# A change to a kernel

A Trainium2 kernel in raw Bass. Each change is traced through the code before it is run; then its result is given, and at the end why.

## The inputs

From the reference program:

~~~python
kernel_name = 'mk_gnn_resnorm_d2_gnn_r8_b397a4'
~~~

The reference program's inputs, by name, type and shape:

~~~text
x: float32 [2500, 256]
src: int32 [80000]
dst: int32 [80000]
edge_attr_64: float32 [80000, 64]
edge_type_8: int32 [80000]
L0_gnn_basis: float32 [4, 256, 256]
L0_gnn_comp: float32 [8, 4]
L0_gnn_loop_weight: float32 [256, 256]
L0_gnn_bias_param: float32 [256]
L1_gnn_W1: float32 [320, 256]
L1_gnn_b1: float32 [256]
L1_gnn_W2: float32 [256, 256]
L1_gnn_b2: float32 [256]
L1_gnn_Wg: float32 [320, 256]
L1_gnn_bg: float32 [256]
L1_gnn_gamma: float32 [256]
L1_gnn_beta: float32 [256]
~~~

## The kernel

This version passes the check below. Parts that the changes do not touch are left out, as marked.

~~~python
from contextlib import ExitStack
import concourse.bass as bass
from concourse import mybir
F32 = mybir.dt.float32
F32R = mybir.dt.float32r
I32 = mybir.dt.int32
ALU = mybir.AluOpType
ACT = mybir.ActivationFunctionType
AX = mybir.AxisListType
P = 128
GROUP = 5
WIDE = 2
QUAD = 4
RING0 = 5
PERIOD = 25
NODES_PER = 4
DRAIN0 = 12
BEAT0 = 12
# ... lines 19 to 25 stand in the diff
    TILES = G * GROUP
    DE = edge_T.shape[0]
    NB, NR = basis.shape[0], comp.shape[0]
    C = D // P
    NT = N // NODE_TILE
    PAIRS = G // 2
    QUADS = G // QUAD
    PER = QUAD * GROUP // WIDE
    CHUNKS = -(-TILES // WIDE)
    NWIN = 2 * QUAD * -(-N // (2 * QUAD * WIN))
# ... lines 36 to 46 stand in the diff
            return ctx.enter_context(nc.sbuf_tensor(name, shape, dt))
        def sem(name):
            return ctx.enter_context(nc.semaphore(name))
        bank = [ctx.enter_context(nc.psum_tensor(f"bank{i}", [P, 512], F32)) for i in range(8)]
        ident = sb("ident", [P, P])
# ... lines 52 to 56 left out
        src_slot = sb("src_slot", [P, RING0, GROUP], I32)
# ... lines 58 to 72 left out
        we_hi = sb("we_hi", [P, 2 * D], F32R)
        we_lo = sb("we_lo", [P, 2 * D], F32R)
# ... lines 75 to 87 left out
        late = sb("late", [1, G])
# ... lines 89 to 91 left out
        with ctx0:
            def sb0(name, shape, dt=F32):
                return ctx0.enter_context(nc.sbuf_tensor(name, shape, dt))
            sumT0 = sb0("sumT0", [P, KB, NPAD])
            x_rows = sb0("x_rows", [P, RING0 * GROUP, D])
            hot = sb0("hot", [P, GROUP, WIN])
            type_hot = sb0("type_hot", [P, GROUP, NR])
            comp_prod = sb0("comp_prod", [P, GROUP, NB, NR])
            comp_e = sb0("comp_e", [P, GROUP, NB])
            x1_s = sb0("x1_s", [P, D])
            xb_s = sb0("xb_s", [P, D])
            with ExitStack() as ctx_i:
                iota_i = ctx_i.enter_context(nc.sbuf_tensor("iota_i", [P, NPAD], I32))
                dst_i = ctx_i.enter_context(nc.sbuf_tensor("dst_i", [P, TILES], I32))
                typ_i = ctx_i.enter_context(nc.sbuf_tensor("typ_i", [P, TILES], I32))
            whot = sb0("whot", [P, 3, GROUP, NB, WIN])
# ... lines 108 to 114 stand in the diff
        msg = sb("msg", [P, QUAD * GROUP, D])
        sum_rows = sb("sum_rows", [P, D])
        f_xb = sb("f_xb", [P, NT, D])
        f_sum = sb("f_sum", [P, C, NODE_TILE])
# ... lines 119 to 124 stand in the diff
        f_rstd = sb("f_rstd", [P, 2, 1])
        f_shift = sb("f_shift", [P, 2, 1])
        ident_set, iota_set, consts = sem("ident_set"), sem("iota_set"), sem("consts")
        edges_in, weights_in = sem("edges_in"), sem("weights_in")
        core_open, core_seeded = sem("core_open"), sem("core_seeded")
        pool_zeroed, floats_ready, iota_ready, rel_ready = (
            sem("pool_zeroed"), sem("floats_ready"), sem("iota_ready"), sem("rel_ready"))
        ext_ready, ext_turned, ext2_ready, span_ready, wide_ready, plan_wide, widest_ready, plan_ready = (
            sem("ext_ready"), sem("ext_turned"), sem("ext2_ready"), sem("span_ready"), sem("wide_ready"),
            sem("plan_wide"), sem("widest_ready"), sem("plan_ready"))
        sums_zero, comp_turned, split_w, w_hi = sem("sums_zero"), sem("comp_turned"), sem("split_w"), sem("w_hi")
        src0_in = [sem(f"src0_in{q}") for q in range(RING0)]
        x_in = [sem(f"x_in{q}") for q in range(RING0)]
        x_used = sem("x_used")
        type_hot_ready, comp_prod_ready, comp_e_ready = (
            sem("type_hot_ready"), sem("comp_prod_ready"), sem("comp_e_ready"))
        hot0_ready, whot_ready, sum0_ready, sum0_added, layer0_summed = (
            sem("hot0_ready"), sem("whot_ready"), sem("sum0_ready"), sem("sum0_added"), sem("layer0_summed"))
        late_ready, late_max_ready, late_flag_ready = sem("late_ready"), sem("late_max_ready"), sem("late_flag_ready")
        xT_in = sem("xT_in")
        staged, mixed, stats_ready, var_ready, std_ready, rstd_ready = (
            sem("staged"), sem("mixed"), sem("stats_ready"), sem("var_ready"), sem("std_ready"), sem("rstd_ready"))
        x1_ready, x1_turned, x1T_ready = sem("x1_ready"), sem("x1_turned"), sem("x1T_ready")
        table_mm, table_ready = sem("table_mm"), sem("table_ready")
        sum1_begun, table_out, xb_ready, xb_out = sem("sum1_begun"), sem("table_out"), sem("xb_ready"), sem("xb_out")
        src1_in = [sem(f"src1_in{q}") for q in range(QUAD)]
        edge_in = [sem(f"edge_in{q}") for q in range(2)]
        edge_hi, edge_split = sem("edge_hi"), sem("edge_split")
        row_in = [sem(f"row_in{q}") for q in range(QUAD * GROUP)]
        z_ready, pre_ready, gate_ready, turned = (
            sem("z_ready"), sem("pre_ready"), sem("gate_ready"), sem("turned"))
        hi_ready, lo_ready, core_ready, msg_ready = (
            sem("hi_ready"), sem("lo_ready"), sem("core_ready"), sem("msg_ready"))
        hot1_ready, sum1_ready, sum1_kept, sum1_turned, sum1_added, layer1_summed = (
            sem("hot1_ready"), sem("sum1_ready"), sem("sum1_kept"), sem("sum1_turned"), sem("sum1_added"),
            sem("layer1_summed"))
        xb_in = sem("xb_in")
        sum_staged, sum_turned, z_normed, gammas_in, r_ready = (
            sem(s) for s in ("sum_staged", "sum_turned", "z_normed", "gammas_in", "r_ready"))
# ... lines 164 to 169 stand in the diff
            return isinstance(v, int)
        def rounds(eng, ring, step):
            for q in range(ring):
                step(q, q, 0)
            with eng.Fori(1, G // ring) as i:
                for q in range(ring):
                    step(q, ring * i + q, i)
            for q in range(G % ring):
                step(q, G - G % ring + q, G // ring)
        def slot0(q):
            return (0, 1, 0, 1, 2)[q % RING0]
        def periods(eng, step):
            for u in range(PERIOD):
                step(u, 0)
            with eng.Fori(1, G // PERIOD) as i:
                for u in range(PERIOD):
                    step(u, i)
            for u in range(DRAIN0):
                step(u, G // PERIOD)
# ... lines 189 to 223 left out
        def beat_at(k, beat, when):
# ... lines 225 to 227 left out
            return beat if not static(beat) or 0 <= beat < QUADS - BEAT0 else None
        def chunk_at(k, i, lag):
            at = k - lag
            if static(i) and not 0 <= PER * i + at < CHUNKS:
                return None
            return PER * i + at, at % PER, i + at // PER
        def chunk_of(tile):
            return tile // WIDE
        def group_at(k, i, lag, tile):
            at = chunk_at(k, i, lag)
            for four in range(QUAD):
                if at and at[1] == chunk_of(four * GROUP + tile):
                    g = QUAD * at[2] + four
                    return None if static(g) and g >= G else (g, four, at[2])
            return None
        def quad_at(k, i, lag):
            if not (at := chunk_at(k, i, lag)):
                return None
            if at[1] == PER - 1:
                return at[2], QUAD
# ... lines 248 to 253 stand in the diff
            return ten * WIDE, slice(ten * WIDE, ten * WIDE + width_of(u))
        def edge_slots(ten):
            return ten * WIDE % (2 * GROUP)
        def msg_slots(u, ten):
            return slice(ten * WIDE, ten * WIDE + width_of(u))
        def row_count(ten, it):
            return 16 * (it + 1)
        def pre_turned(u, ten):
            return bank[ten % 2][:, :].rearrange("p (c e) -> p c e", c=C)[:, :, 0:width_of(u) * P]
        def by_edge(first, u, ten):
            return bank[first + ten % 2][:, 0:width_of(u) * D].rearrange("p (j d) -> p j d", d=D)
        def settle(eng):
            eng.sem_inc(passed, 1)
        def nodes(n):
            return bass.ds(n * NODE_TILE, NODE_TILE)
        block = ctx.enter_context(nc.Block())
        @block.sync
        def _(sp):
            sp.dma_start(dst_i[:, :], dst).then_inc(edges_in, 16)
            sp.dma_start(typ_i[:, :], etype).then_inc(edges_in, 16)
            sp.dma_start(comp_bc[:, :],
                         comp.rearrange("(o r) b -> o (r b)", o=1).to_broadcast([P, NR * NB])).then_inc(edges_in, 16)
            def load_src0(q, g, i):
# ... lines 277 to 309 stand in the diff
        def _(pool):
            pool.memset(ident[:, :], 0.0).then_inc(pool_zeroed, 1)
            pool.iota(iota_i[:, :], [[1, NPAD]], base=0, channel_multiplier=0).then_inc(iota_set, 1)
            pool.wait_ge(pool_zeroed, 1)
            pool.affine_select(out=ident[:, :], in_=ident[:, :], compare_op=ALU.not_equal, fill=1.0,
                               base=0, pattern=[[-1, P]], channel_multiplier=1).then_inc(ident_set, 1)
            def gather_x(q, g, i):
                pool.wait_ge(src0_in[q], 16 * (i + 1))
                if not (static(g) and g < RING0):
                    pool.wait_ge(x_used, g - (RING0 - 1))
                    settle(pool)
                for j in range(GROUP):
                    pool.indirect_dma_start(
                        out=x_rows[:, q * GROUP + j, :], out_offset=None, in_=x,
                        in_offset=bass.IndirectOffsetOnAxis(ap=src_slot[:, q, j:j + 1], axis=0)).then_inc(x_in[q], 16)
            rounds(pool, RING0, gather_x)
            pool.wait_ge(table_out, 16 * NT)
            def gather_rows(four, g, it):
                pool.wait_ge(src1_in[four], 16 * (it + 1))
                settle(pool)
                for j in range(GROUP):
                    at = four * GROUP + j
                    if at % WIDE == 0 and not (static(it) and it == 0):
                        pool.wait_ge(msg_ready, PER * it + at // WIDE - (PER - 1))
# ... lines 334 to 340 left out
        def _(act):
# ... lines 342 to 344 left out
            for k in range(2, KB):
                act.activation(sumT0[:, k, :], zero[:, 0:1].to_broadcast([P, NPAD]), ACT.Copy).then_inc(sums_zero, 1)
# ... lines 347 to 363 left out
            ]:
                act.dma_start(to, at).then_inc(weights_in, 16)
            for c in range(C):
                act.activation(sumT1[:, c, N:NPAD], zero[:, 0:1].to_broadcast([P, NPAD - N]), ACT.Copy).then_inc(sums_zero, 1)
            act.wait_ge(plan_ready, 2)
            widest = act.value_load(span_i[0:1, 0:1], min_val=0, max_val=N)
            T = NODE_TILE
            def begin(n):
                if not (static(n) and n == 0):
                    act.wait_ge(mixed, n)
                act.activation(stage[:, :, :], sumT0[:, :, nodes(n)], ACT.Copy).then_inc(staged, 1)
            def load_xT(n):
                act.dma_start(xT_s[:, :, :], xT[:, :, nodes(n)]).then_inc(xT_in, 16)
            def dense(n):
# ... lines 378 to 385 left out
                act.activation(x1T[:, :, :].rearrange("p c n -> p (c n)"), bank[1][:, 0:C * T],
                               ACT.Copy).then_inc(x1T_ready, 1)
            def store_table(n):
                act.wait_ge(xb_ready, n + 1)
                act.dma_start(xb_dram[nodes(n), :], xb_s[0:T, :]).then_inc(xb_out, 16)
# ... lines 391 to 393 left out
                act.activation(sumT1[:, :, nodes(n)], x1T[:, :, :], ACT.Copy).then_inc(sum1_begun, 1)
            load_xT(0)
            with act.If(widest < WIN):
                def tile(n, i, m):
                    dense(n)
                    if not (static(n) and n == NT - 1):
                        i, m = (i, m + 1) if m < NODES_PER - 1 else (i + 1, 0)
                        before = groups_before(n + 1, i, m)
                        act.wait_ge(sum0_added, min(before, G) if static(before) else before)
# ... lines 403 to 408 left out
                with act.Fori(1, NT // NODES_PER - 1) as i:
                    for m in range(NODES_PER):
                        tile(NODES_PER * i + m, i, m)
                for m in range(NODES_PER):
                    tile(NT - NODES_PER + m, NT // NODES_PER - 1, m)
            with act.Else():
# ... lines 415 to 418 left out
                with act.Fori(1, NT - 1) as n:
                    begin(n)
                    dense(n)
                    store_table(n)
                begin(NT - 1)
                dense(NT - 1)
# ... lines 425 to 434 stand in the diff
                if not (static(beat) and beat == 0):
                    act.wait_ge(sum_turned, beat)
                act.activation(f_sum[:, :, :], sumT1[:, :, nodes(beat)], ACT.Copy).then_inc(sum_staged, 1)
            def deviation(beat):
# ... lines 439 to 445 left out
            def norms(beat):
# ... lines 447 to 452 left out
                if not (static(beat) and beat == NT):
# ... lines 454 to 460 left out
            def layer1(windows):
                def keep(s, wide):
# ... lines 463 to 465 left out
                    act.activation(sum_rows[0:wide, :], bank[6][0:wide, 0:D], ACT.Copy).then_inc(sum1_kept, 1)
                def tick(k, i, beat):
                    if at := chunk_at(k, i, 0):
                        u, ten, _ = at
# ... lines 470 to 477 left out
                    if at := chunk_at(k, i, 0):
                        u, ten, _ = at
                        act.wait_ge(pre_ready, u + 1)
                        gates = rows[:, row_slots(u, ten)[1], D:2 * D]
                        act.activation(gates, gates, ACT.Sigmoid).then_inc(gate_ready, 1)
# ... lines 483 to 486 left out
                        act.activation(by_edge(4, u, ten), b2_bc[:, :].rearrange("p (o d) -> p o d", o=1).to_broadcast(
                            [P, width_of(u), D]), ACT.Copy).then_inc(core_seeded, 1)
# ... lines 489 to 498 left out
                    if windows == 1:
                        if (m := beat_at(k, beat, 9)) is not None:
                            act.wait_ge(sum1_added, QUAD * i)
# ... lines 502 to 528 left out
        def _(pe):
            pe.wait_ge(ident_set, 1)
            pe.wait_ge(ext_ready, 2)
            for s in range(2):
                pe.transpose(bank[s][0:G, 0:P], ext[:, s, 0:G], ident[:, :]).then_inc(ext_turned, 1)
            pe.wait_ge(wide_ready, 2)
            for s in range(2):
                pe.matmul(bank[2 + s][:, 0:G], ext_wide[0:G, s, :], ident[0:G, 0:G]).then_inc(plan_wide, 1)
            pe.wait_ge(plan_ready, 2)
            widest = pe.value_load(span_i[0:1, 0:1], min_val=0, max_val=N)
            T = NODE_TILE
            def mix_x(n):
# ... lines 541 to 549 left out
                for c in range(C):
                    pe.matmul(bank[0][0:T, 0:D], xT_s[:, c, :], loop_sb[:, c, :], start=False, stop=False)
            def mix_sums(n, half):
                if half == 0:
                    pe.wait_ge(staged, n + 1)
                for k in range(half * KB // 2, (half + 1) * KB // 2):
                    last = pe.matmul(bank[0][0:T, 0:D], stage[:, k, :], basis_sb[:, k, :], start=False,
                                     stop=(k == KB - 1))
                if half == 1:
                    last.then_inc(mixed, 1)
            def turn_x1(n):
# ... lines 561 to 563 left out
                for c in range(C):
                    last = pe.transpose(bank[1][:, c * T:(c + 1) * T], x1_s[0:T, c * P:(c + 1) * P], ident[0:T, 0:T])
                last.then_inc(x1_turned, 1)
            def table(n):
                pe.wait_ge(x1T_ready, n + 1)
                if not (static(n) and n == 0):
                    pe.wait_ge(table_ready, n)
# ... lines 571 to 576 stand in the diff
                    if not first:
                        pe.wait_ge(sum0_added, s - 1)
                    for c in range(C):
                        for j in range(GROUP):
                            last = pe.matmul(bank[5 + slot][:, c * NB * WIN:(c + 1) * NB * WIN],
# ... lines 582 to 584 left out
                    last.then_inc(sum0_ready, 1)
                def group(q, g, i):
                    pe.wait_ge(x_in[q], 16 * GROUP * (i + 1))
                    if windows == 1:
                        step(q, slot0(q), g, static(g) and g < 2)
                        return
                    first = static(g) and g == 0
                    settle(pe)
                    if first:
                        for w in range(2):
                            step(q, w, w, True)
                    with pe.Fori(1 if first else 0, windows // 2 - 1) as w:
                        for v in range(2):
                            step(q, v, g * windows + 2 * w + v, False)
# ... lines 599 to 604 stand in the diff
                                      (2, lambda n: mix_sums(n, 1)), (4, turn_x1), (5, table)):
                        if (n := node0_at(u, i, lag)) is not None:
                            work(n)
                def whole(n):
                    mix_x(n)
                    mix_sums(n, 0)
# ... lines 611 to 620 stand in the diff
            with pe.If(widest < WIN):
                layer0(1)
            with pe.Else():
                layer0(NWIN)
            pe.wait_ge(split_w, 4)
            def turn_sums(beat):
# ... lines 627 to 629 left out
                settle(pe)
                for c in range(C):
                    last = pe.transpose(bank[7][0:T, D + c * P:D + (c + 1) * P], f_sum[:, c, :], ident[:, :])
                last.then_inc(sum_turned, 1)
            def layer1(windows):
                def sums(s, groups, first_msg, hots):
# ... lines 636 to 638 left out
                    for j in range(GROUP):
                        for four in range(groups):
                            last = pe.matmul(bank[6][four * WIN:(four + 1) * WIN, 0:D], hot1[:, four, j, :],
                                             msg[:, first_msg(four) + j, :], start=(j == 0), stop=(j == GROUP - 1))
                    last.then_inc(sum1_ready, 1)
                def turn(s, wide):
                    pe.wait_ge(sum1_kept, s + 1)
                    if not (static(s) and s == 0):
                        pe.wait_ge(sum1_added, QUAD * s)
                    settle(pe)
                    for c in range(C):
                        last = pe.transpose(bank[7][:, c * P:c * P + wide], sum_rows[0:wide, c * P:(c + 1) * P],
                                            ident[0:wide, 0:wide])
                    last.then_inc(sum1_turned, 1)
                def edge_products(k, i, lag):
                    u, ten, _ = chunk_at(k, i, lag)
                    width = width_of(u)
                    if at := group_at(k, i, lag, 0):
                        pe.wait_ge(edge_split, 2 * (at[0] + 1))
                    if not (static(u) and u < 2):
                        pe.wait_ge(lo_ready, u - 1)
                        pe.wait_ge(pre_ready, u - 1)
                    at = edge_slots(ten)
                    pair = edge_r[:, :, :].rearrange("p q e -> p (q e)")
# ... lines 663 to 671 stand in the diff
                        last = pe.matmul(to, lhs, we_lo[:, D:2 * D], start=False, stop=True)
                    last.then_inc(z_ready, 1)
                def turn_rows(u, ten, it):
                    at, _ = row_slots(u, ten)
                    width = width_of(u)
                    for j in range(width):
                        pe.wait_ge(row_in[at + j], row_count(ten, it))
                        for c in range(C):
                            to = (c * 2 + j) * P
                            last = pe.matmul(bank[ten % 2][:, to:to + P], rows[:, at + j, c * P:(c + 1) * P],
                                             ident[:, :], is_transpose=True, start=False,
                                             stop=(j == width - 1 and c == C - 1), skip_group_check=True)
                    last.then_inc(turned, 1)
                def second_product(u, ten):
                    pe.wait_ge(lo_ready, u + 1)
                    pe.wait_ge(core_seeded, u + 1)
                    for j in range(width_of(u)):
                        to = bank[4 + ten % 2][:, j * D:(j + 1) * D]
                        for c in range(C):
                            hi = h_hi[:, ten % 2, c, j * P:(j + 1) * P]
# ... lines 692 to 694 left out
                            last = pe.matmul(to, lo, w2_hi[:, c, :], start=False, stop=(c == C - 1),
                                             skip_group_check=True)
                    last.then_inc(core_ready, 1)
                def tick(k, i, beat):
# ... lines 699 to 704 left out
                    if windows == 1 and (at := quad_at(k, i, 2)):
                        s, groups = at
                        pe.wait_ge(msg_ready, PER * s + chunk_of(groups * GROUP - 1) + 1)
                        sums(s, groups, lambda four: GROUP * four, QUAD * s + groups)
                    if windows > 1 and (at := group_at(k, i, 2, GROUP - 1)):
                        g, own, it = at
                        pe.wait_ge(msg_ready, PER * it + chunk_of(own * GROUP + GROUP - 1) + 1)
# ... lines 712 to 730 left out
                for b in range(2):
                    pe.matmul(bank[4 + b][:, :], we_hi[:, 0:P], we_hi[:, :]).then_inc(core_open, 1)
# ... lines 733 to 745 left out
        def _(dve):
# ... lines 747 to 752 left out
            dve.tensor_copy(dst_f[:, :], dst_i[:, :]).then_inc(floats_ready, 1)
            dve.tensor_copy(typ_f[:, :], typ_i[:, :]).then_inc(floats_ready, 1)
            dve.tensor_copy(comp_T[:, :, :], comp_bc[:, :].rearrange("p (r b) -> p b r", r=NR)).then_inc(comp_turned, 1)
            dve.wait_ge(floats_ready, 2)
            by_group = dst_f[:, :].rearrange("p (g j) -> p g j", j=GROUP)
            dve.tensor_reduce(ext[:, 0, 0:G], by_group, AX.X, ALU.min).then_inc(ext_ready, 1)
            dve.tensor_reduce(ext[:, 1, 0:G], by_group, AX.X, ALU.max).then_inc(ext_ready, 1)
            dve.wait_ge(ext_turned, 2)
            dve.tensor_reduce(ext2[0:G, 0:1], bank[0][0:G, 0:P], AX.X, ALU.min).then_inc(ext2_ready, 1)
            dve.tensor_reduce(ext2[0:G, 1:2], bank[1][0:G, 0:P], AX.X, ALU.max).then_inc(ext2_ready, 1)
            dve.wait_ge(ext2_ready, 2)
            dve.tensor_tensor(ext2[0:G, 2:3], ext2[0:G, 1:2], ext2[0:G, 0:1], ALU.subtract).then_inc(span_ready, 1)
            dve.wait_ge(span_ready, 1)
            dve.tensor_copy(ext_wide[0:G, 0, :], ext2[0:G, 0:1].to_broadcast([G, P])).then_inc(wide_ready, 1)
            dve.tensor_copy(ext_wide[0:G, 1, :], ext2[0:G, 2:3].to_broadcast([G, P])).then_inc(wide_ready, 1)
            dve.wait_ge(plan_wide, 2)
            dve.tensor_copy(base_row[0:1, 0:G], bank[2][0:1, 0:G]).then_inc(plan_ready, 1)
            dve.tensor_tensor(dst_rel[:, :].rearrange("p (g j) -> p g j", j=GROUP), by_group,
                              bank[2][:, 0:G].rearrange("p (g o) -> p g o", o=1).to_broadcast([P, G, GROUP]),
                              ALU.subtract).then_inc(rel_ready, 1)
            dve.tensor_reduce(span_f[0:1, 0:1], bank[3][0:1, 0:G], AX.X, ALU.max).then_inc(widest_ready, 1)
            dve.wait_ge(iota_set, 1)
            dve.tensor_copy(iota[:, :], iota_i[:, :]).then_inc(iota_ready, 1)
            dve.wait_ge(iota_ready, 1)
            for i in range(G // PERIOD):
                first = i * NODES_PER * NODE_TILE
                rounds_of = PERIOD // RING0
                dve.tensor_tensor(
# ... lines 781 to 784 left out
                    ALU.subtract).then_inc(late_ready, 1)
            dve.wait_ge(late_ready, G // PERIOD)
# ... lines 787 to 801 left out
            def make_hot(to, g, window, ready):
                shape = [P, GROUP, WIN]
# ... lines 804 to 809 left out
            def layer0(windows):
                def comp_of_edges(g):
# ... lines 812 to 817 left out
                    shape = [P, GROUP, NB, NR]
# ... lines 819 to 824 left out
                    dve.tensor_reduce(comp_e[:, :, :], comp_prod[:, :, :, :], AX.X, ALU.add).then_inc(comp_e_ready, 1)
                    dve.wait_ge(comp_e_ready, g + 1)
                def weigh(slot, g, s, window, first):
# ... lines 828 to 831 left out
                    shape = [P, GROUP, NB, WIN]
                    dve.tensor_tensor(
                        whot[:, slot, :, :, :],
                        hot[:, :, :].rearrange("p j (o w) -> p j o w", o=1).to_broadcast(shape),
                        comp_e[:, :, :].rearrange("p j (b o) -> p j b o", o=1).to_broadcast(shape),
                        ALU.mult).then_inc(whot_ready, 1)
                def add(slot, s, base):
# ... lines 839 to 841 left out
                    to = sumT0[:, :, bass.ds(base, WIN)]
                    dve.tensor_tensor(to, to, bank[5 + slot][:, 0:KB * WIN].rearrange("p (k w) -> p k w", k=KB),
                                      ALU.add).then_inc(sum0_added, 1)
                def release_rows():
                    dve.sem_inc(x_used, 1)
                if windows == 1:
                    def time(u, i):
                        if at := group0_at(u, i):
# ... lines 850 to 861 stand in the diff
                        if u == 0 and static(i) and i == G // PERIOD:
                            dve.wait_ge(sum0_added, G)
                            dve.sem_inc(layer0_summed, 1)
                    periods(dve, time)
                else:
                    def group(q, g, i):
                        comp_of_edges(g)
                        settle(dve)
                        first = static(g) and g == 0
                        if first:
                            for w in range(2):
                                weigh(w, g, w, w, True)
                                add(w, w, w * WIN)
                        with dve.Fori(1 if first else 0, windows // 2) as w:
                            for v in range(2):
                                s = g * windows + 2 * w + v
# ... lines 878 to 883 stand in the diff
                        add_beta(n)
# ... lines 885 to 895 stand in the diff
                dve.tensor_copy(w2_hi[:, :, :], w2[:, :, :]).then_inc(w_hi, 1)
                dve.wait_ge(w_hi, 2)
                dve.tensor_tensor(we_lo[:, :], we[:, :], we_hi[:, :].bitcast(F32), ALU.subtract).then_inc(split_w, 2)
                dve.tensor_tensor(w2_lo[:, :, :], w2[:, :, :], w2_hi[:, :, :].bitcast(F32),
                                  ALU.subtract).then_inc(split_w, 2)
            T = NODE_TILE
            def variance0(n):
                dve.wait_ge(mixed, n + 1)
                dve.bn_stats(stats[0:T, :], bank[0][0:T, 0:D]).then_inc(stats_ready, 1)
                dve.wait_ge(stats_ready, n + 1)
                settle(dve)
                dve.bn_aggr(mv[0:T, :], stats[0:T, :]).then_inc(var_ready, 1)
            def norm0(n):
# ... lines 909 to 913 left out
                dve.tensor_scalar(x1_s[0:T, :], bank[0][0:T, 0:D], mv[0:T, 0:1], rstd[0:T, 0:1], ALU.subtract,
                                  ALU.mult).then_inc(x1_ready, 1)
            def add_beta(n):
                if not (static(n) and n == 0):
                    dve.wait_ge(xb_out, 16 * n)
                dve.wait_ge(x1_ready, n + 1)
                dve.tensor_tensor(xb_s[0:T, :], x1_s[0:T, :], beta_bc[0:T, :], ALU.add).then_inc(xb_ready, 1)
            def table(n):
# ... lines 922 to 924 left out
                dve.tensor_tensor(table_s[0:T, :], bank[2][0:T, :], bx_bc[0:T, :], ALU.add).then_inc(table_ready, 1)
            with dve.If(widest < WIN):
                layer0(1)
            with dve.Else():
                layer0(NWIN)
            dve.wait_ge(sums_zero, KB + C)
# ... lines 931 to 937 stand in the diff
                dve.wait_ge(fstats_ready[h], n + 1)
                settle(dve)
                dve.bn_aggr(f_mv[0:T, h, :], f_stats[0:T, h, :]).then_inc(fvar_ready[h], 1)
            def variance_of_sums(beat):
                dve.wait_ge(sum_turned, beat + 1)
                variance(0, beat, bank[7][0:T, D:2 * D])
# ... lines 944 to 954 left out
            def add_residual(beat):
                dve.wait_ge(gammas_in, beat + 1)
                dve.tensor_tensor(f_z[0:T, :], f_z[0:T, :],
                                  f_xb[0:T, bass.ds(beat, 1), :].rearrange("p o d -> p (o d)"),
                                  ALU.add).then_inc(r_ready, 1)
# ... lines 960 to 968 left out
            def layer1(windows):
# ... lines 970 to 973 left out
                dve.wait_ge(sum1_begun, NT)
# ... lines 975 to 978 left out
                def add(s, four, base, before):
# ... lines 980 to 983 left out
                    to = sumT1[:, :, bass.ds(base, WIN)]
                    turned_rows = bank[7][:, 0:C * P].rearrange("p (c w) -> p c w", c=C)
                    dve.tensor_tensor(to, to, turned_rows[:, :, four * WIN:(four + 1) * WIN],
                                      ALU.add).then_inc(sum1_added, 1)
                def tick(k, i, beat):
                    def weigh_messages(u, ten, it):
                        if ten == 0 and not (static(it) and it == 0):
                            dve.wait_ge(sum1_ready, it if windows == 1 else QUAD * STEPS * it)
                        dve.wait_ge(gate_ready, u + 1)
                        dve.wait_ge(core_ready, u + 1)
                        dve.tensor_tensor(msg[:, msg_slots(u, ten), :], rows[:, row_slots(u, ten)[1], D:2 * D],
                                          by_edge(4, u, ten), ALU.mult).then_inc(msg_ready, 1)
                    if at := chunk_at(k, i, 0):
                        u, ten, it = at
# ... lines 998 to 1006 stand in the diff
                        u, ten, it = at
                        dve.wait_ge(hi_ready, u + 1)
                        half, wide = ten % 2, width_of(u) * P
                        dve.scalar_tensor_tensor(out=h_lo[:, half, :, 0:wide], in0=pre_turned(u, ten), scalar=0.0,
                                                 in1=h_hi[:, half, :, 0:wide].bitcast(F32), op0=ALU.max,
                                                 op1=ALU.subtract).then_inc(lo_ready, 1)
# ... lines 1013 to 1015 left out
                    if windows == 1:
                        if at := group_at(k, i, 3, 0):
                            g, four, it = at
                            spread(four, g, it, None)
                        early, late_two = (5, 6) if static(i) and i == QUADS else (7, 9)
                        if at := quad_at(k, i, early):
                            bases[:] = bases_of(*at)
                            if (m := beat_at(k, beat, PER + k)) is not None:
                                dve.wait_ge(z_normed, m + 1)
                            for four in range(min(at[1], 2)):
                                add(at[0], four, bases[four], QUAD * at[0] + four)
# ... lines 1027 to 1055 left out
                dve.wait_ge(sum1_added, G * windows)
# ... lines 1057 to 1063 left out
                dve.wait_ge(xb_in, 16 * NT)
                if windows == 1:
                    add_residual(NT - 2)
                    variance_of_residual(NT - 2)
                    whole(NT - 1)
                else:
                    whole(0)
                    with dve.Fori(1, NT) as n:
                        whole(n)
                scale_and_shift(NT)
# ... lines 1074 to 1077 left out
def kernel(x, src, dst, edge_attr_64, edge_type_8, L0_gnn_basis, L0_gnn_comp, L0_gnn_loop_weight,
           L0_gnn_bias_param, L1_gnn_W1, L1_gnn_b1, L1_gnn_W2, L1_gnn_b2, L1_gnn_Wg, L1_gnn_bg,
           L1_gnn_gamma, L1_gnn_beta):
    import numpy as np
    import concourse.bacc as bacc
    from concourse.bass_utils import run_bass_kernel_spmd
    x = np.asarray(x)
    N, D = x.shape
    E = np.asarray(src).shape[0]
# ... lines 1087 to 1092 stand in the diff
        "src": laid(np.asarray(src).reshape(tiles // GROUP, GROUP, P).transpose(0, 2, 1)),
# ... lines 1094 to 1099 stand in the diff
        "beta": laid(L1_gnn_beta),
    }
    nc = bacc.Bacc("TRN2", target_bir_lowering=False, num_devices=1)
    args = {name: nc.dram_tensor(f"in_{name}", a.shape, mybir.dt.from_np(a.dtype), kind="ExternalInput").ap()
            for name, a in arrays.items()}
    out = nc.dram_tensor("out_rows", [N, D], F32, kind="ExternalOutput").ap()
    build(nc, **args, out=out)
    r = run_bass_kernel_spmd(nc, [{f"in_{name}": a for name, a in arrays.items()}], core_ids=[0])
    return r.results[0]["out_rows"]
~~~

## The check

Each version is built for the chip and then run in the instruction-level simulator with its race detector on. The run must end, and the outputs must be finite and agree with the reference within bounds. A version can fail by a data race, a semaphore race, a deadlock, NaN or inf, wrong values, a read of memory that it has not written, or a refusal by the build. The simulator fills memory that was never written with NaN and refuses most reads of bytes that still belong to an earlier tile.

## Change 1, to the kernel above

~~~diff
--- before.py
+++ after.py
@@ -19,7 +19,8 @@
 WIN = 32
 NODE_TILE = 125
 EPS = 1e-5
-def build(nc, x, xT, src, dst, etype, edge_T, basis, comp, loop_w, bias0,
+SPILLED = (2, 4, 7, 9)
+def build(nc, x, xT, src, dst, etype, edge_T, edge_spilled_T, basis, comp, loop_w, bias0,
           W1, b1, W2, b2, Wg, bg, gamma, beta, out):
     N, D = x.shape
     G = src.shape[0]
@@ -36,11 +37,14 @@
     STEPS = NWIN // QUAD
     NPAD = NWIN * WIN
     KB = C * NB
+    SPILLS = len(SPILLED) * QUADS
+    assert SPILLS == G - 1
     assert G % QUAD == 1 and NT * NODE_TILE == N and 2 * DE == P and KB == 8
     assert G == NT // NODES_PER * PERIOD and PERIOD == RING0 * (NODES_PER + 1)
     GE = GROUP * P
     h_table = nc.dram_tensor("node_table", [N, 2 * D], F32, kind="Internal").ap()
     xb_dram = nc.dram_tensor("x1_beta_rows", [N, D], F32, kind="Internal").ap()
+    z_dram = nc.dram_tensor("edge_gates", [SPILLS, P, WIDE * D], F32, kind="Internal").ap()
     ctx = ExitStack()
     with ctx:
         def sb(name, shape, dt=F32):
@@ -108,7 +112,10 @@
             stage = sb0("stage", [P, KB, NODE_TILE])
             table_s = sb0("table_s", [P, 2 * D])
             x1T = sb0("x1T", [P, C, NODE_TILE])
-        edge_f = sb("edge_f", [P, 2, GE])
+            e0_f = sb0("e0_f", [DE, WIDE * P])
+            e0_r = sb0("e0_r", [P, WIDE * P], F32R)
+            z0_s = sb0("z0_s", [P, WIDE * D])
+        edge_f = sb("edge_f", [DE, 2, GE])
         edge_r = sb("edge_r", [P, 2, GE], F32R)
         h_hi = sb("h_hi", [P, 2, C, 2 * P], F32R)
         h_lo = sb("h_lo", [P, 2, C, 2 * P], F32R)
@@ -119,6 +126,7 @@
         f_z = sb("f_z", [P, D])
         f_out = sb("f_out", [P, D])
         rows = sb("rows", [P, QUAD * GROUP, 2 * D])
+        z_s = sb("z_s", [P, len(SPILLED), WIDE * D])
         f_stats = sb("f_stats", [P, 2, 6])
         f_mv = sb("f_mv", [P, 2, 2])
         f_std = sb("f_std", [P, 2, 1])
@@ -164,6 +172,9 @@
         fstats_ready, fvar_ready = ([sem(f"{s}{h}") for h in range(2)] for s in ("fstats_ready", "fvar_ready"))
         fstd_ready, frstd_ready, fshift_ready, out_normed = (
             sem(s) for s in ("fstd_ready", "frstd_ready", "fshift_ready", "out_normed"))
+        e0_in, e0_hi, e0_split = sem("e0_in"), sem("e0_hi"), sem("e0_split")
+        z0_ready, z0_kept, z0_out = sem("z0_ready"), sem("z0_kept"), sem("z0_out")
+        z_in = [sem(f"z_in{j}") for j in range(len(SPILLED))]
         passed = sem("passed")
         out_done = sem("out_done")
         def static(v):
@@ -248,6 +259,10 @@
             if static(at[0]) and at[0] == CHUNKS - 1:
                 return at[2], G % QUAD
             return None
+        def spilled(u, ten):
+            return ten in SPILLED and not (static(u) and u >= PER * QUADS)
+        def spill_at(g, lag):
+            return None if static(g) and not 0 <= g - lag < SPILLS else g - lag
         def width_of(u):
             return TILES - WIDE * u if static(u) and u == CHUNKS - 1 else WIDE
         def row_slots(u, ten):
@@ -277,33 +292,61 @@
                 if not (static(g) and g < RING0):
                     sp.wait_ge(x_in[q], 16 * GROUP * i)
                 sp.dma_start(src_slot[:, q, :], src[g, :, :]).then_inc(src0_in[q], 16)
-            rounds(sp, RING0, load_src0)
+            def load_spilled(s):
+                if not (static(s) and s == 0):
+                    sp.wait_ge(e0_split, s)
+                sp.dma_start(e0_f[:, :], edge_spilled_T[:, bass.ds(s * WIDE * P, WIDE * P)]).then_inc(e0_in, 16)
+            def store_gates(s):
+                sp.wait_ge(z0_kept, s + 1)
+                sp.dma_start(z_dram[bass.ds(s, 1), :, :].rearrange("o p d -> (o p) d"),
+                             z0_s[:, :]).then_inc(z0_out, 16)
+            def load0(q, g, i):
+                if not (static(g) and g >= G):
+                    load_src0(q, g, i)
+                if (s := spill_at(g, RING0 + 2)) is not None:
+                    store_gates(s)
+                if (s := spill_at(g, RING0)) is not None:
+                    load_spilled(s)
+            for g in range(2 * RING0):
+                load0(g % RING0, g, g // RING0)
+            with sp.Fori(2, G // RING0) as i:
+                for q in range(RING0):
+                    load0(q, RING0 * i + q, i)
+            for g in range(G, SPILLS + RING0 + 2):
+                load0(g % RING0, g, g // RING0)
             sp.wait_ge(layer0_summed, 1)
             sp.wait_ge(staged, NT)
             def load_edges(four, it):
                 g, q = QUAD * it + four, four % 2
                 if not (static(g) and g < 2):
                     sp.wait_ge(edge_split, 2 * (g - 1))
-                for half in range(2):
-                    sp.dma_start(edge_f[half * DE:(half + 1) * DE, q, :],
-                                 edge_T[:, bass.ds(g * GE, GE)]).then_inc(edge_in[q], 16)
+                sp.dma_start(edge_f[:, q, :], edge_T[:, bass.ds(g * GE, GE)]).then_inc(edge_in[q], 16)
                 if not (static(it) and it == 0):
                     for j in range(GROUP):
                         sp.wait_ge(row_in[four * GROUP + j], 16 * it)
                 sp.dma_start(src_slot[:, four, :], src[g, :, :]).then_inc(src1_in[four], 16)
+            def load_gates(j, it):
+                if not (static(it) and it == 0):
+                    sp.wait_ge(pre_ready, PER * it + SPILLED[j] + 1 - PER)
+                sp.dma_start(z_s[:, j, :], z_dram[bass.ds(len(SPILLED) * it + j, 1), :, :].rearrange(
+                    "o p d -> (o p) d")).then_inc(z_in[j], 16)
             def load_nodes(n):
                 sp.dma_start(f_xb[0:NODE_TILE, bass.ds(n, 1), :].rearrange("p o d -> p (o d)"),
                              xb_dram[nodes(n), :]).then_inc(xb_in, 16)
+            sp.wait_ge(z0_out, 16 * SPILLS)
             for four in range(QUAD):
                 load_edges(four, 0)
+                load_gates(four, 0)
             sp.wait_ge(xb_out, 16 * NT)
             with sp.Fori(1, NT + 1) as it:
                 for four in range(QUAD):
                     load_edges(four, it)
+                    load_gates(four, it)
                 load_nodes(it - 1)
             with sp.Fori(NT + 1, QUADS) as it:
                 for four in range(QUAD):
                     load_edges(four, it)
+                    load_gates(four, it)
             load_edges(0, QUADS)
             sp.wait_ge(out_done, 16 * NT)
         @block.gpsimd
@@ -425,10 +468,10 @@
                 store_table(NT - 1)
             def split_hi(four, it):
                 g, q = QUAD * it + four, four % 2
-                act.wait_ge(edge_in[q], 32 * (2 * it + four // 2 + 1))
+                act.wait_ge(edge_in[q], 16 * (2 * it + four // 2 + 1))
                 if not (static(g) and g < 2):
                     act.wait_ge(z_ready, PER * it + chunk_of((four - 1) * GROUP - 1) + 1)
-                act.activation(edge_r[:, q, :], edge_f[:, q, :], ACT.Copy).then_inc(edge_hi, 1)
+                act.activation(edge_r[0:DE, q, :], edge_f[:, q, :], ACT.Copy).then_inc(edge_hi, 1)
             split_hi(0, 0)
             split_hi(1, 0)
             def stage_sums(beat):
@@ -571,6 +614,18 @@
                 for c in range(C):
                     last = pe.matmul(bank[2][0:T, :], x1T[:, c, :], wx[:, c, :], start=(c == 0), stop=(c == C - 1))
                 last.then_inc(table_mm, 1)
+            def spilled_gates(s):
+                if static(s) and s == 0:
+                    pe.wait_ge(split_w, 4)
+                pe.wait_ge(e0_split, s + 1)
+                if not (static(s) and s == 0):
+                    pe.wait_ge(z0_kept, s)
+                for j in range(WIDE):
+                    lhs = e0_r[:, j * P:(j + 1) * P]
+                    to = bank[3][:, j * D:(j + 1) * D]
+                    pe.matmul(to, lhs, we_hi[:, D:2 * D], start=True, stop=False)
+                    last = pe.matmul(to, lhs, we_lo[:, D:2 * D], start=False, stop=True)
+                last.then_inc(z0_ready, 1)
             def layer0(windows):
                 def step(q, slot, s, first):
                     pe.wait_ge(whot_ready, s + 1)
@@ -599,6 +654,8 @@
                     step(q, 0, g * windows + windows - 2, False)
                     step(q, 1, g * windows + windows - 1, False)
                 def time(u, i):
+                    if (s := spill_at(PERIOD * i + u, 2)) is not None:
+                        spilled_gates(s)
                     if at := group0_at(u, i):
                         group(at[1], at[0], PERIOD // RING0 * i + u // RING0)
                     for lag, work in ((0, mix_x), (1, lambda n: mix_sums(n, 0)),
@@ -611,10 +668,15 @@
                     mix_sums(n, 1)
                     turn_x1(n)
                     table(n)
+                def alone(q, g, i):
+                    if (s := spill_at(g, 2)) is not None:
+                        spilled_gates(s)
+                    group(q, g, i)
                 if windows == 1:
                     periods(pe, time)
                 else:
-                    rounds(pe, RING0, group)
+                    rounds(pe, RING0, alone)
+                    spilled_gates(SPILLS - 1)
                     whole(0)
                     with pe.Fori(1, NT) as n:
                         whole(n)
@@ -663,9 +725,10 @@
                     edges = pair[:, at * P:(at + width) * P]
                     for c in range(C):
                         for part in (we_hi, we_lo):
-                            pe.matmul(bank[ten % 2][:, c * 2 * P:(c * 2 + width) * P], part[:, c * P:(c + 1) * P], edges,
-                                      start=(c == 0 and part is we_hi), stop=False, skip_group_check=True)
-                    for j in range(width):
+                            last = pe.matmul(bank[ten % 2][:, c * 2 * P:(c * 2 + width) * P],
+                                             part[:, c * P:(c + 1) * P], edges,
+                                             start=(c == 0 and part is we_hi), stop=False, skip_group_check=True)
+                    for j in range(0 if spilled(u, ten) else width):
                         lhs = pair[:, (at + j) * P:(at + j + 1) * P]
                         to = bank[2 + ten % 2][:, j * D:(j + 1) * D]
                         pe.matmul(to, lhs, we_hi[:, D:2 * D], start=True, stop=False)
@@ -850,12 +913,13 @@
                             g, q = at
                             comp_of_edges(g)
                             weigh(slot0(q), g, g, None, static(g) and g < 2)
+                        if u == 2 and static(i) and i == 0:
+                            split_weights()
                         if not static(i) or 0 < PERIOD * i + u <= G:
                             g = PERIOD * i + u
                             add(slot0(u - 1), g - 1, base_of(g - 1))
                             release_rows()
-                        if u == 8 and static(i) and i == 0:
-                            split_weights()
+                        spill(PERIOD * i + u)
                         for lag, work in ((3, variance0), (4, norm0), (5, add_beta), (6, table)):
                             if (n := node0_at(u, i, lag)) is not None:
                                 work(n)
@@ -878,6 +942,8 @@
                                 weigh(v, g, s, 2 * w + v, False)
                                 add(v, s, (2 * w + v) * WIN)
                         release_rows()
+                        settle(dve)
+                        spill(g)
                     def whole(n):
                         variance0(n)
                         norm0(n)
@@ -885,11 +951,24 @@
                         table(n)
                     split_weights()
                     rounds(dve, RING0, group)
+                    spill(G)
                     dve.wait_ge(sum0_added, G * windows)
                     dve.sem_inc(layer0_summed, 1)
                     whole(0)
                     with dve.Fori(1, NT) as n:
                         whole(n)
+            def spill(g):
+                if (s := spill_at(g, 2)) is not None:
+                    dve.wait_ge(z0_ready, s + 1)
+                    if not (static(s) and s == 0):
+                        dve.wait_ge(z0_out, 16 * s)
+                    dve.tensor_copy(z0_s[:, :], bank[3][:, :]).then_inc(z0_kept, 1)
+                if (s := spill_at(g, 1)) is not None:
+                    dve.wait_ge(e0_in, 16 * (s + 1))
+                    dve.tensor_copy(e0_r[0:DE, :], e0_f[:, :]).then_inc(e0_hi, 1)
+                    dve.wait_ge(e0_hi, s + 1)
+                    dve.tensor_tensor(e0_r[DE:P, :], e0_f[:, :], e0_r[0:DE, :].bitcast(F32),
+                                      ALU.subtract).then_inc(e0_split, 1)
             def split_weights():
                 dve.wait_ge(weights_in, 16 * 16)
                 dve.tensor_copy(we_hi[:, :], we[:, :]).then_inc(w_hi, 1)
@@ -931,7 +1010,7 @@
             def split_lo(g, q, half):
                 dve.wait_ge(edge_hi, g + 1)
                 at = slice(half * GE // 2, (half + 1) * GE // 2)
-                dve.tensor_tensor(edge_r[DE:P, q, at], edge_f[DE:P, q, at], edge_r[DE:P, q, at].bitcast(F32),
+                dve.tensor_tensor(edge_r[DE:P, q, at], edge_f[:, q, at], edge_r[0:DE, q, at].bitcast(F32),
                                   ALU.subtract).then_inc(edge_split, 1)
             def variance(h, n, of):
                 dve.bn_stats(f_stats[0:T, h, :], of).then_inc(fstats_ready[h], 1)
@@ -998,9 +1077,15 @@
                         at, slots = row_slots(u, ten)
                         for j in range(width_of(u)):
                             dve.wait_ge(row_in[at + j], row_count(ten, it))
-                        dve.wait_ge(z_ready, u + 1)
                         gates = rows[:, slots, D:2 * D]
-                        dve.tensor_tensor(gates, by_edge(2, u, ten), gates, ALU.add).then_inc(pre_ready, 1)
+                        if spilled(u, ten):
+                            j = SPILLED.index(ten)
+                            dve.wait_ge(z_in[j], 16 * (it + 1))
+                            z = z_s[:, j, :].rearrange("p (j d) -> p j d", d=D)
+                        else:
+                            dve.wait_ge(z_ready, u + 1)
+                            z = by_edge(2, u, ten)
+                        dve.tensor_tensor(gates, z, gates, ALU.add).then_inc(pre_ready, 1)
                     if at := chunk_at(k, i, 2):
                         weigh_messages(*at)
                     if at := chunk_at(k, i, 0):
@@ -1087,6 +1172,10 @@
     tiles = E // P
     def laid(a):
         return np.ascontiguousarray(np.asarray(a))
+    per = QUAD * GROUP // WIDE
+    bodies = tiles // (QUAD * GROUP)
+    in_steps = np.asarray(edge_attr_64)[:bodies * per * WIDE * P].reshape(bodies, per, WIDE * P, -1)
+    spilled_steps = in_steps[:, list(SPILLED)]
     arrays = {
         "x": laid(x),
         "xT": laid(x.T.reshape(D // P, P, N).transpose(1, 0, 2)),
@@ -1094,6 +1183,7 @@
         "dst": laid(np.asarray(dst).reshape(tiles, P).T),
         "etype": laid(np.asarray(edge_type_8).reshape(tiles, P).T),
         "edge_T": laid(np.asarray(edge_attr_64).T),
+        "edge_spilled_T": laid(spilled_steps.transpose(3, 0, 1, 2).reshape(spilled_steps.shape[3], -1)),
         "basis": laid(L0_gnn_basis), "comp": laid(L0_gnn_comp), "loop_w": laid(L0_gnn_loop_weight),
         "bias0": laid(L0_gnn_bias_param), "W1": laid(L1_gnn_W1), "b1": laid(L1_gnn_b1), "W2": laid(L1_gnn_W2),
         "b2": laid(L1_gnn_b2), "Wg": laid(L1_gnn_Wg), "bg": laid(L1_gnn_bg), "gamma": laid(L1_gnn_gamma),
~~~

### Trace

1. The hunks in order.
 - Header: `SPILLED = (2, 4, 7, 9)`, new argument `edge_spilled_T`, `SPILLS`, DRAM `z_dram`.
 - SBUF: `e0_f`, `e0_r`, `z0_s` join the `sb0` scope after `x1T`. `edge_f` becomes `[DE, 2, GE]`. `z_s` (four slots of 512 floats) goes after `rows`.
 - Semaphores `e0_in`, `e0_hi`, `e0_split`, `z0_ready`, `z0_kept`, `z0_out`, `z_in[4]`. Helpers `spilled`, `spill_at`.
 - SP: `load0` interleaves `load_src0`, `store_gates`, `load_spilled`; in layer 1, one edge DMA per group plus `load_gates`.
 - ACT: `split_hi` waits for 16 per load and writes `edge_r[0:DE]`.
 - PE: `spilled_gates` into bank 3, and layer 1 skips the gate products of spilled chunks.
 - DVE: `split_weights` moves to u == 2; `spill` is added, `split_lo` reads partitions 0:DE, and `pre` reads `z_s` or the bank.
 - Host: builds `edge_spilled_T`.

2. Sizes. `pre_turned` lays C*2*P floats in a 512-float bank, so C = 2, D = 256, NB = 4. The asserts give G = 25k with k % 4 == 1, and `ext_turned` puts G on partitions, so G is 25 or 125. `beat_at` allows beats up to QUADS - BEAT0, and the end runs `whole(NT - 1)`. G = 125 gives QUADS = 31 and 19 beats, with NT = 20. G = 25 would give a negative range. So N = 2500, TILES = 625, NWIN = 80, NPAD = 2560, SPILLS = 124 = G - 1. The assert holds.

3. Does the layer 0 pipeline deadlock? SP at g = 9 waits for `z0_kept` 3, which DVE raises in `spill(4)`. That needs source group 4 at most, already loaded. `load_spilled(s)` with s = g - 5 waits for `e0_split` s, raised in DVE's `spill(s)`. PE's `spilled_gates(s)` at time s + 2 waits for `e0_split` s + 1 from `spill(s + 1)` and `z0_kept` s from that same call. At s = 0 it waits for `split_w` 4, and DVE runs `split_weights` at u == 2 before `add` and `spill(2)`. SP's ends: the loop covers g = 10..124, then g = 125..130; the load of s = 123 is at 128 and its store at 130. No cycle appears in the printed lines.

4. Bank 3 in layer 0. The plan reads bank 3 through `span_f` on DVE before layer 0, and PE's first new write follows `e0_split` 1, a later DVE increment. Each later write waits for `z0_kept` s. The sum slots are banks 5 to 7 and the node work uses 0 to 2. This closes.

5. Does layer 1 count correctly? `edge_in[q]` receives 16 for each load and the wait is 16*(2*it + four//2 + 1): for it = 1, four = 3 that is 64, the fourth load of q = 1. In a spilled chunk `last` is the final product into the transposed bank, so `z_ready` still rises once per chunk. The chunk's bank 2/3 is merely unused. `load_gates(j, it)` waits for `pre_ready` of chunk 10*(it-1) + SPILLED[j], the previous reader of that slot. `split_lo` reads partitions 0:64 for both SBUF inputs and writes 64:128, so both inputs start in the same quadrant. These close.

6. What bytes do the new early buffers occupy? `iota_i`, `dst_i`, `typ_i` sit in `ctx_i`, which closes before `whot` is allocated, so `whot` and its followers reuse those bytes. From that common base: `iota_i` 0..10240, `dst_i` 10240..12740, `typ_i` 12740..15240. The other list: `whot` 3*5*4*32*4 = 7680, `stage` 8*125*4 = 4000 → 11680, `table_s` 2048 → 13728, `x1T` 1000 → 14728, then `e0_f` 14728..15752. `e0_f` overlaps `typ_i` by 512 bytes on partitions 0..63. Rounding to 32 or 64 bytes moves both ends by tens of bytes only.

7. Is the first write of `e0_f` ordered after the use of `typ_i`? SP reaches `load_spilled(0)` at g = 5. Before it stands `sp.wait_ge(x_in[q], 16 * GROUP * i)`, that is `x_in[0]` ≥ 80. POOL raises it after `src0_in[0]`; for g < RING0 it does not wait for `x_used`. Its earlier wait is `pool_zeroed`, its own. At s = 0 `load_spilled` skips the `e0_split` wait. DVE's `dve.tensor_copy(typ_f[:, :], typ_i[:, :])` raises `floats_ready`, for which neither SP nor POOL waits before this point. SP never waits for `edges_in` either. The write is therefore unordered with DVE's read.

8. `z_s` next. After `ctx0` closes, `edge_f` starts at the base of `sumT0`. Sum: 5120 + 5120 + 4096 + 4096 = 18432 through `h_lo`; `msg` 20480 → 38912; `sum_rows` → 39936; `f_xb` 20480 → 60416; `f_sum` 1000 → 61416; `f_z`, `f_out` → 63464; `rows` 40960 → 104424; `z_s` 104424..112616. The old scope, with NR = 8: `sumT0` 81920, `x_rows` → 107520, `hot` → 108160, `type_hot` → 108320, `comp_prod` → 108960, `comp_e` → 109040, `x1_s` 109040..110064, `xb_s` 110064..111088. `z_s` slot 2 is 108520..110568 and covers `x1_s`; slot 3 is 110568..112616 and covers half of `xb_s`.

9. Is `load_gates(2, 0)` ordered after the last use of `x1_s`? SP's waits before it are `layer0_summed` 1, `staged` NT, `z0_out` 16*124, and those in `load_edges`. `staged` NT is raised by ACT's `begin(NT - 1)`, before `mix_sums`, `mixed`, `variance0` and `norm0`, which writes `x1_s` for tile 19; `turn_x1` and `add_beta` then read it, and `store_table` reads `xb_s`. The `edge_split` waits in `load_edges` of four = 2, 3 require 2 and 4, from `split_lo`. DVE reaches those only after its whole layer 0 program. Does this close the suspicion? `load_edges(2, 0)` has g = 2, static and not < 2, so it waits for `edge_split` 2. DVE's `split_lo` calls lie after the `dve.If` block in the printed order, so all `x1_s` work on DVE precedes slot 2. PE's `turn_x1` also precedes, through `table`, for DVE's table add waits on PE's product. So the `x1_s` suspicion closes.

10. `xb_s`, slot 3: the store of tile 19 is a DMA reading `xb_s`, completed only at `xb_out` 16*NT. SP waits for this after all four `load_gates(four, 0)`. DVE's `add_beta(19)` waits only for 16*19. Nothing printed orders `load_gates(3, 0)` after the end of that read, so this is a second unordered pair, at bytes 110568..111088.

11. Weighing. Values, counts and host layout hold; no deadlock was found. The step 7 overlap is met first, near the start, on every schedule as a missing order: the SP write into `e0_f` against DVE's read of `typ_i`. Step 10 is a second such race. The forecast is a data race.

Verdict before the run: it fails with a data race (chance of passing: 6 in 100).

### Result

The version failed with a data race.

~~~text
RaceCondition: Single-core race (core 0)
WRITE(e0_f) without proper synchronization with prior op READ(typ_i) which is DVE instruction #7, but this WRITE is only synchronized with DVE instructions through #0. The current op is SDMA packets on HWDGE queue of SP (qSPDynamicHW) engines 0,1,2,3,4,5,6,7,8,9,10,11,12,13,14,15 (#9 on engine 0).
Prior Instruction I-11522 : DVE TensorCopy out=[dt.float32@typ_f_set:[[625, 128], [1, 625]]] in=[dt.int32@typ_i_set:[[625, 128], [1, 625]]]  update:S[floats_ready]++1
Current Instruction I-62 :  SP DMACopy out=[dt.float32@e0_f_set:[[256, 64], [1, 256]]] in=[dt.float32@in_edge_spilled_T_set:[[31744, 64], [1, 256]]] queue=qSPDynamicHW mode=Copy oob_is_err=True cce_op=AluOpType.bypass single_packet=False ant_dge_precooked=False  update:S[e0_in]+=16
~~~

## Trying a fix

Step 7 found it: the WRITE of `e0_f`, SP's I-62, lacks an order after the READ of `typ_i`, DVE instruction #7 (I-11522), which raises `floats_ready`. SP needs that count. Step 10's `xb_s` race also needs mending; slot 2, 108520..110568, overlaps `xb_s` too.

~~~diff
--- before.py
+++ after.py
@@ -294,5 +294,7 @@
                 sp.dma_start(src_slot[:, q, :], src[g, :, :]).then_inc(src0_in[q], 16)
             def load_spilled(s):
-                if not (static(s) and s == 0):
+                if static(s) and s == 0:
+                    sp.wait_ge(floats_ready, 2)
+                else:
                     sp.wait_ge(e0_split, s)
                 sp.dma_start(e0_f[:, :], edge_spilled_T[:, bass.ds(s * WIDE * P, WIDE * P)]).then_inc(e0_in, 16)
@@ -335,8 +337,8 @@
                              xb_dram[nodes(n), :]).then_inc(xb_in, 16)
             sp.wait_ge(z0_out, 16 * SPILLS)
+            sp.wait_ge(xb_out, 16 * NT)
             for four in range(QUAD):
                 load_edges(four, 0)
                 load_gates(four, 0)
-            sp.wait_ge(xb_out, 16 * NT)
             with sp.Fori(1, NT + 1) as it:
                 for four in range(QUAD):
~~~

`floats_ready` 2 follows both integer copies on DVE, whose inputs SP has already requested, so the first `e0_f` load cannot overtake them. The `xb_out` wait now stands before every `z_s` load; ACT issues those stores before `split_hi(0, 0)`, so they need no layer 1 edge load and no cycle forms. No space or count changes. A further overlap or order hidden in left-out lines remains the main risk; passing is likely. Chance of passing: 79 in 100.

The patched version passed the check.

The run confirms the order on `floats_ready` before the first load of `e0_f`; the patched version was not run on a chip. That wait cures the reported fault. The hoisted `xb_out` wait closes the race of step 10, but that hunk was not tested alone. It also holds back `load_edges(0, 0)` and `load_edges(1, 0)`, which touch no `xb_s` byte by step 8's layout. The forecast's place for ACT's stores rests, for the narrow branch, on left-out lines.

## Why change 1 failed

The rule comes from the architecture page of the Trainium skill: engines run in parallel, and unsynchronised access to one memory is a real hazard. Before the change SP wrote none of the bytes of `ctx_i` after its own loads of `dst_i` and `typ_i`; its first loads into bytes of a closed scope came after `layer0_summed` and `staged`. The other DMA loads of layer 1 ended below `x1_s` and `xb_s`. A chip could read edge bytes as edge types; how often is not run.

The trace in hindsight. The forecast was right. Step 7 decided it, on the byte overlap of step 6. Step 10's range holds for `load_gates(3, 0)`, but the step leaves out slot 2. By step 8's own numbers slot 2 ends at 110568 and `xb_s` starts at 110064, so `load_gates(2, 0)` hits 504 bytes of it as well; the exposed range is 110064..111088. Step 8's "with NR = 8" agrees with the printed shape of `L0_gnn_comp`, [8, 4]. The message's 625 and 31744 = 124 * 256 confirm TILES and SPILLS of step 2. The second race is in no message and stays likely, not run; the patched version lacks it, since `sp.wait_ge(xb_out, 16 * NT)` now precedes `load_gates(0, 0)`.

To carry over. When a change adds a buffer behind a closed allocation scope, add up the bytes to see which dead buffers it covers. Then check that the first write to each of those bytes, above all by a DMA whose first trip skips its wait, is ordered after every earlier read and write of them.
